# A change to a kernel

A Trainium2 kernel in Tile for eight cores. Each change is traced through the code before it is run; then its result is given, and at the end why.

## The inputs

From the reference program:

~~~python
kernel_name = 'mk_recurrent_d1_jaxref_r4_8e75fa'
~~~

The reference program's inputs, by name, type and shape, before any split over the cores:

~~~text
L0_attn_x: bfloat16 [8, 1024, 256]
L0_attn_Wq: bfloat16 [256, 256]
L0_attn_Wk: bfloat16 [256, 256]
L0_attn_Wv: bfloat16 [256, 256]
L0_attn_Wo: bfloat16 [256, 256]
L0_attn_rel_emb: bfloat16 [32, 16]
L0_ffn_router_weight: bfloat16 [8, 256]
L0_ffn_gate_up_proj: bfloat16 [8, 512, 256]
L0_ffn_down_proj: bfloat16 [8, 256, 256]
~~~

## The kernel

This version passes the check below. Lines that stand in the diff are not repeated here, as marked.

~~~python
import numpy as np
import ml_dtypes
from math import log
import concourse.bass as bass
# ... lines 5 to 16 stand in the diff
    return {
        "L0_attn_x": (MESH, None, None),
        "L0_ffn_gate_up_proj": (MESH, None, None),
        "L0_ffn_down_proj": (MESH, None, None),
    }
def _rope_table():
    inv = 1.0 / 10000.0 ** (np.arange(0, HD, 2, dtype=np.float32) / HD)
    fr = np.outer(np.arange(S, dtype=np.float32), inv)
    emb = np.concatenate([fr, fr], -1)
    blk = np.concatenate([np.cos(emb).T, np.sin(emb).T], 0)
    return np.tile(blk, (4, 1)).astype(np.float32)
def _buckets():
    rp = np.arange(256)
    large = 16 + (np.log(np.maximum(rp.astype(np.float32), 1.0) / np.float32(16)) / np.float32(log(8)) * np.float32(16)).astype(np.int32)
    return np.where(rp < 16, rp, np.minimum(large, 31))
def _bias_onehot():
    b = _buckets()
    o = np.zeros((33, 384), np.float32)
    for j in range(383):
        d = j - 127
        if d < 0:
            o[32, j] = 1.0
        else:
            o[b[d], j] += 1.0
            o[31, j] -= 1.0
    return o
# ... lines 43 to 85 stand in the diff
        VA = kp.tile([128, NT, H, 17], BF, name="VA")
        EB = kp.tile([128, H, 256], BF, name="EB")
        wall = kp.tile([128, 8, 1536], BF, name="wall")
# ... lines 89 to 274 stand in the diff
~~~

## The check

Each version is built for the chip and then run in the instruction-level simulator with its race detector on. The run must end, and the outputs must be finite and agree with the reference within bounds. A version can fail by a data race, a semaphore race, a deadlock, NaN or inf, wrong values, a read of memory that it has not written, or a refusal by the build. The simulator fills memory that was never written with NaN and refuses most reads of bytes that still belong to an earlier tile. Tile gives a tile its slot at its first write; tiles of one tag take their slots in the order in which the code first writes them, while other ready work may be reordered; a deadlock over slots is found when the kernel is built.

## Change 1, to the kernel above

~~~diff
--- before.py
+++ after.py
@@ -5,12 +5,16 @@
 from concourse import mybir
 F32 = mybir.dt.float32
 BF = mybir.dt.bfloat16
+I32 = mybir.dt.int32
+U32 = mybir.dt.uint32
 ACT = mybir.ActivationFunctionType
 ALU = mybir.AluOpType
 AX = mybir.AxisListType
 BFN = ml_dtypes.bfloat16
 S, D, H, HD, E, F = 1024, 256, 16, 16, 8, 256
 NT = S // 128
+NSL = 23
+RW = 260
 MESH = ("core_a", "core_b", "hbm")
 GROUP = [list(range(8))]
 def input_shard_spec():
@@ -43,43 +47,79 @@
 def _dupsum():
     r = np.arange(128)
     return ((r[:, None] // 32 == r[None] // 32) & (r[:, None] % 16 == r[None] % 16)).astype(np.float32)
+def _bf_consts():
+    i = np.eye(128, dtype=np.float32)
+    u = np.triu(np.ones((128, 128), np.float32), 1)
+    return np.concatenate([i, i[::-1], _dupsum(), u, np.ones((128, 128), np.float32)], 1).astype(BFN)
+def _row_ids():
+    t = np.arange(NT)[None, :, None] * 128 + np.arange(128)[:, None, None]
+    return (t + 1024 * np.arange(2)[None, None, :]).astype(np.int32)
+def _small_consts():
+    e = np.arange(8, dtype=np.float32)
+    t = np.arange(24, dtype=np.float32)
+    return np.tile(np.concatenate([e, t])[None], (128, 1)).astype(np.float32)
 def kernel(tc, ins, outs):
     nc = tc.nc
     x = ins["L0_attn_x"]
     out = outs[0]
-    c_id = nc.inline_tensor(np.eye(128, dtype=np.float32).astype(BFN), name="c_ident")
-    c_flip = nc.inline_tensor(np.eye(128, dtype=np.float32)[::-1].astype(BFN), name="c_flip")
+    c_bf = nc.inline_tensor(_bf_consts(), name="c_bf")
     c_rope = nc.inline_tensor(_rope_table(), name="c_rope")
     c_oh = nc.inline_tensor(_bias_onehot().astype(BFN), name="c_bias_onehot")
-    c_dup = nc.inline_tensor(_dupsum().astype(BFN), name="c_dupsum")
+    c_rid = nc.inline_tensor(_row_ids().reshape(128, 16), name="c_rid")
+    c_sm = nc.inline_tensor(_small_consts(), name="c_small")
     eb_dram = nc.dram_tensor("eb_scratch", [16, 384], BF)
-    with tc.sbuf_pool(name="const", bufs=1) as cp, tc.sbuf_pool(name="keep", bufs=1) as kp:
+    xg_d = nc.dram_tensor("xg_scratch", [NSL * 128, RW], BF)
+    y_d = nc.dram_tensor("y_scratch", [2 * S, D], BF)
+    with (
+        tc.sbuf_pool(name="const", bufs=1) as cp,
+        tc.sbuf_pool(name="keep", bufs=1) as kp,
+        tc.sbuf_pool(name="tmp", bufs=2) as tp,
+        tc.psum_pool(name="psS", bufs=2) as pS,
+        tc.psum_pool(name="psA", bufs=1) as pA,
+        tc.psum_pool(name="psM", bufs=3) as pM,
+    ):
+        def misc(dt=F32):
+            t = pM.tile([128, 512], F32, tag="m")
+            return t if dt == F32 else t[:].bitcast(BF)
         xb = kp.tile([128, NT, D], BF, name="xb")
-        nc.sync.dma_start(out=xb[:], in_=x[0].rearrange("(t p) d -> p t d", p=128))
-        ident = cp.tile([128, 128], BF, name="ident")
-        nc.scalar.dma_start(out=ident[:], in_=c_id[:, :])
-        flip = cp.tile([128, 128], BF, name="flip")
-        nc.scalar.dma_start(out=flip[:], in_=c_flip[:, :])
+        xr = x[0].rearrange("(t p) d -> p t d", p=128)
+        nc.sync.dma_start(out=xb[:, 0:4, :], in_=xr[:, 0:4, :])
+        nc.scalar.dma_start(out=xb[:, 4:8, :], in_=xr[:, 4:8, :])
+        cbf = cp.tile([128, 640], BF, name="cbf")
+        nc.sync.dma_start(out=cbf[:], in_=c_bf[:, :])
+        ident, flip, dup, utri, ones = (cbf[:, i * 128:(i + 1) * 128] for i in range(5))
         wraw = {}
         for nm in ("Wq", "Wk", "Wv", "Wo"):
-            w = cp.tile([128, 2, D], BF, name="w_" + nm)
-            (nc.scalar if nm in ("Wq", "Wv") else nc.sync).dma_start(out=w[:], in_=ins["L0_attn_" + nm][:, :].rearrange("(b p) n -> p b n", p=128))
-            wraw[nm] = w
+            wraw[nm] = cp.tile([128, 2, D], BF, name="w_" + nm)
+        def loadw(eng, nm):
+            eng.dma_start(out=wraw[nm][:], in_=ins["L0_attn_" + nm][:, :].rearrange("(b p) n -> p b n", p=128))
+        gu = cp.tile([128, 4, D], BF, name="gu")
+        nc.sync.dma_start(out=gu[:], in_=ins["L0_ffn_gate_up_proj"][0].rearrange("(b p) d -> p b d", p=128))
+        dn = cp.tile([128, 2, F], BF, name="dn")
+        nc.scalar.dma_start(out=dn[:], in_=ins["L0_ffn_down_proj"][0].rearrange("(b p) d -> p b d", p=128))
+        rw = cp.tile([E, D], BF, name="rw")
+        nc.scalar.dma_start(out=rw[:], in_=ins["L0_ffn_router_weight"][:, :])
+        loadw(nc.sync, "Wq")
+        loadw(nc.scalar, "Wk")
         rope = cp.tile([128, S], F32, name="rope")
         nc.sync.dma_start(out=rope[:], in_=c_rope[:, :])
-        dup = cp.tile([128, 128], BF, name="dup")
-        nc.scalar.dma_start(out=dup[:], in_=c_dup[:, :])
         oh = cp.tile([33, 384], BF, name="oh")
         nc.scalar.dma_start(out=oh[:], in_=c_oh[:, :])
         rel = cp.tile([33, H], BF, name="rel")
         nc.vector.memset(rel[:], -30000.0)
         nc.scalar.dma_start(out=rel[0:32, :], in_=ins["L0_attn_rel_emb"][:, :])
-        rw = cp.tile([E, D], BF, name="rw")
-        nc.scalar.dma_start(out=rw[:], in_=ins["L0_ffn_router_weight"][:, :])
-        gu = cp.tile([128, 4, D], BF, name="gu")
-        nc.sync.dma_start(out=gu[:], in_=ins["L0_ffn_gate_up_proj"][0].rearrange("(b p) d -> p b d", p=128))
-        dn = cp.tile([128, 2, F], BF, name="dn")
-        nc.sync.dma_start(out=dn[:], in_=ins["L0_ffn_down_proj"][0].rearrange("(b p) d -> p b d", p=128))
+        loadw(nc.sync, "Wv")
+        sm = cp.tile([128, 32], F32, name="sm")
+        nc.sync.dma_start(out=sm[:], in_=c_sm[:, :])
+        xn = kp.tile([128, NT, 2, RW], BF, name="xn")
+        rid = cp.tile([128, 16], I32, name="rid")
+        nc.sync.dma_start(out=rid[:], in_=c_rid[:, :])
+        loadw(nc.sync, "Wo")
+        fill = kp.tile([128, RW], BF, name="fill")
+        nc.gpsimd.memset(fill[:], 2.0)
+        nc.scalar.dma_start(out=xg_d[:, :].rearrange("(s p) d -> p s d", p=128), in_=fill[:].unsqueeze(1).to_broadcast([128, NSL, RW]))
+        for t in range(NT):
+            nc.gpsimd.tensor_copy(xn[:, t, :, 256:258].bitcast(I32), rid[:, 2 * t:2 * t + 2].unsqueeze(2))
         xnT = kp.tile([128, 2, S], BF, name="xnT")
         QT = [kp.tile([128, S], BF, name="QT%d" % g) for g in range(4)]
         KT = [kp.tile([128, S], BF, name="KT%d" % g) for g in range(4)]
@@ -89,186 +129,258 @@
         G = kp.tile([128, NT, D], F32, name="G")
         ctx = kp.tile([128, NT, D], BF, name="ctx")
         ymine = kp.tile([128, NT, D], BF, name="ymine")
-        with tc.psum_pool(name="ps1", bufs=2) as pp, tc.sbuf_pool(name="tmp1", bufs=2) as tp:
-            wmine = kp.tile([128, 1536], BF, name="wmine")
-            for db in range(2):
-                pt = pp.tile([128, 512], BF, tag="ptw")
-                for fb in range(4):
-                    nc.tensor.transpose(pt[:, fb * 128:(fb + 1) * 128], gu[:, fb, db * 128:(db + 1) * 128], ident[:])
-                nc.vector.tensor_copy(wmine[:, db * 512:(db + 1) * 512], pt[:])
-            pt = pp.tile([128, 512], BF, tag="ptw")
-            for fb in range(2):
-                for hb in range(2):
-                    nc.tensor.transpose(pt[:, fb * 256 + hb * 128: fb * 256 + hb * 128 + 128], dn[:, hb, fb * 128:(fb + 1) * 128], ident[:])
-            nc.vector.tensor_copy(wmine[:, 1024:1536], pt[:])
-            with tc.collective(replica_groups=GROUP, shared_outs=[wall[:]], sems=1) as cc:
-                (recv,) = cc.sems
-                cc.remote_dma_broadcast_einops(wall[:], wmine[:], remote_sem=recv, repeat="R p f -> S p R f")
-                cc.wait_inc(recv, 16, acquire=[wall[:]])
-            pb = pp.tile([128, 512], F32, tag="pa")
-            nc.tensor.matmul(pb[0:16, 0:384], lhsT=rel[:], rhs=oh[:], start=True, stop=True)
-            eb0 = tp.tile([16, 384], BF, name="eb0")
-            nc.scalar.activation(eb0[:], pb[0:16, 0:384], ACT.Exp)
-            nc.sync.dma_start(out=eb_dram[:, :], in_=eb0[:])
-            ebr = tp.tile([128, H, 256], BF, name="ebr", bufs=1)
-            nc.sync.dma_start(out=ebr[:], in_=bass.AP(eb_dram, 0, [[1, 128], [384, 16], [1, 256]]))
-            for h in range(0, H, 2):
-                pe = pp.tile([128, 512], F32, tag="pa")
-                nc.tensor.matmul(pe[:], lhsT=flip[:], rhs=ebr[:, h:h + 2, :].rearrange("p h c -> p (h c)"), start=True, stop=True)
-                nc.vector.tensor_copy(EB[:, h:h + 2, :].rearrange("p h c -> p (h c)"), pe[:])
-            st = tp.tile([128, NT, 6], F32, name="st")
-            mv = tp.tile([128, NT, 2], F32, name="mv")
-            for t in range(NT):
+        st = tp.tile([128, NT, 6], F32, name="st", bufs=1)
+        mv = tp.tile([128, NT, 2], F32, name="mv", bufs=1)
+        ve = tp.tile([128, NT], F32, name="ve", bufs=1)
+        mh = tp.tile([128, NT], F32, name="mh", bufs=1)
+        rstd = tp.tile([128, NT], F32, name="rstd", bufs=1)
+        nc.gpsimd.memset(mh[:], -0.5)
+        for hf in range(2):
+            ts = slice(4 * hf, 4 * hf + 4)
+            for t in range(4 * hf, 4 * hf + 4):
                 nc.vector.bn_stats(st[:, t, :], xb[:, t, :])
                 nc.vector.bn_aggr(mv[:, t, :], st[:, t, :])
-            ve = tp.tile([128, NT], F32, name="ve")
-            nc.vector.tensor_scalar(ve[:], mv[:, :, 1], 1e-5, None, ALU.add)
-            mh = tp.tile([128, NT], F32, name="mh")
-            nc.gpsimd.memset(mh[:], -0.5)
-            rstd = tp.tile([128, NT], F32, name="rstd")
-            nc.gpsimd.tensor_tensor(rstd[:], ve[:], mh[:], ALU.pow)
-            xn = tp.tile([128, NT, D], BF, name="xn")
+            nc.vector.tensor_scalar(ve[:, ts], mv[:, ts, 1], 1e-5, None, ALU.add)
+            nc.gpsimd.tensor_tensor(rstd[:, ts], ve[:, ts], mh[:, ts], ALU.pow)
+            for t in range(4 * hf, 4 * hf + 4):
+                nc.vector.tensor_scalar(xn[:, t, 0, 0:256], xb[:, t, :], mv[:, t, 0:1], rstd[:, t:t + 1], ALU.subtract, ALU.mult)
+                nc.gpsimd.tensor_copy(xn[:, t, 1, 0:256], xn[:, t, 0, 0:256])
+            for db in range(2):
+                px = misc(BF)
+                for i in range(4):
+                    nc.tensor.transpose(px[:, i * 128:(i + 1) * 128], xn[:, 4 * hf + i, 0, db * 128:(db + 1) * 128], ident)
+                nc.vector.tensor_copy(xnT[:, db, hf * 512:hf * 512 + 512], px[:, 0:512])
+        prt = misc(BF)
+        rwT = tp.tile([128, 2, E], BF, name="rwT", bufs=1)
+        for b in range(2):
+            nc.tensor.transpose(prt[:, b * 8:b * 8 + 8], rw[:, b * 128:(b + 1) * 128], ident[0:8, 0:8])
+        nc.vector.tensor_copy(rwT[:], prt[:, 0:16].rearrange("p (b e) -> p b e", b=2))
+        plg = misc()
+        for t in range(NT):
+            for b in range(2):
+                nc.tensor.matmul(plg[:, t * 8:t * 8 + 8], lhsT=xnT[:, b, t * 128:(t + 1) * 128], rhs=rwT[:, b, :], start=b == 0, stop=b == 1)
+        r1 = lambda shape, dt, nm: tp.tile(shape, dt, name=nm, bufs=1)
+        lg = r1([128, NT, E], F32, "lg")
+        nc.vector.tensor_copy(lg[:], plg[:, 0:64].rearrange("p (t e) -> p t e", t=NT))
+        srt = r1([128, NT, 8], F32, "srt")
+        ix = r1([128, NT, 8], U32, "ix")
+        for t in range(NT):
+            nc.vector.max(srt[:, t, :], lg[:, t, :])
+            nc.vector.max_index(ix[:, t, :], srt[:, t, :], lg[:, t, :])
+        ixf = r1([128, NT, 2], F32, "ixf")
+        nc.vector.tensor_copy(ixf[:], ix[:, :, 0:2])
+        pick = r1([128, NT, 2, E], BF, "pick")
+        nc.vector.tensor_tensor(pick[:].rearrange("p t k e -> p (t k) e"), ixf[:].rearrange("p t k -> p (t k)").unsqueeze(2).to_broadcast([128, 16, 8]),
+                                sm[:, 0:8].unsqueeze(1).to_broadcast([128, 16, 8]), ALU.is_equal)
+        both = r1([128, NT, E], BF, "both")
+        nc.vector.tensor_tensor(both[:], pick[:, :, 0, :], pick[:, :, 1, :], ALU.add)
+        prk = misc()
+        rk = prk[:, 0:72].rearrange("p (t e) -> p t e", e=8)
+        nc.tensor.matmul(rk[:, 0:8, :], lhsT=utri, rhs=both[:], start=True, stop=False, skip_group_check=True)
+        for t in range(NT):
+            nc.tensor.matmul(rk[:, t + 1:9, :], lhsT=ones, rhs=both[:, t, :].unsqueeze(1).to_broadcast([128, 8 - t, E]), start=False, stop=t == NT - 1, skip_group_check=True)
+        ni = r1([128, E], I32, "ni")
+        nc.vector.tensor_scalar(ni[:], rk[:, 8, :], 127.0, None, ALU.add)
+        ns = r1([128, E], I32, "ns")
+        nc.vector.tensor_scalar(ns[:], ni[:], 7, None, ALU.logical_shift_right)
+        nf = r1([128, E], F32, "nf")
+        nc.vector.tensor_copy(nf[:], ns[:])
+        one8 = r1([128, E], F32, "one8")
+        nc.gpsimd.memset(one8[:], 1.0)
+        end = r1([128, E], F32, "end")
+        nc.vector.tensor_tensor_scan(end[:], one8[:], nf[:], 0.0, ALU.mult, ALU.add)
+        beg = r1([128, E], F32, "beg")
+        nc.vector.tensor_tensor(beg[:], end[:], nf[:], ALU.subtract)
+        nc.vector.tensor_scalar(beg[:], beg[:], 128.0, None, ALU.mult)
+        slot = r1([128, NT, E], F32, "slot")
+        nc.vector.tensor_tensor(slot[:], rk[:, 0:8, :], beg[:].unsqueeze(1).to_broadcast([128, NT, E]), ALU.add)
+        sel = r1([128, NT, 2, E], F32, "sel")
+        nc.vector.tensor_tensor(sel[:], pick[:], slot[:].unsqueeze(2).to_broadcast([128, NT, 2, E]), ALU.mult)
+        sid = r1([128, NT, 2], F32, "sid")
+        nc.vector.tensor_reduce(sid[:], sel[:], AX.X, ALU.add)
+        sidx = r1([128, 16], U32, "sidx")
+        nc.vector.tensor_copy(sidx[:], sid[:].rearrange("p t k -> p (t k)"))
+        scat = []
+        for t in range(NT):
+            for k in range(2):
+                i = nc.gpsimd.indirect_dma_start(
+                    out=xg_d[:, :], out_offset=bass.IndirectOffsetOnAxis(ap=sidx[:, 2 * t + k:2 * t + k + 1], axis=0),
+                    in_=xn[:, t, k, :], in_offset=None)
+                for p in scat:
+                    tc.declare_no_dep(i.ins, p.ins, reason="slots are distinct")
+                scat.append(i)
+        cmpt = r1([128, 24, E], F32, "cmpt")
+        nc.vector.tensor_tensor(cmpt[:], end[:].unsqueeze(1).to_broadcast([128, 24, E]), sm[:, 8:32].unsqueeze(2).to_broadcast([128, 24, E]), ALU.is_le)
+        etf = r1([128, 24], F32, "etf")
+        nc.vector.tensor_reduce(etf[:], cmpt[:], AX.X, ALU.add)
+        eti = r1([128, 24], I32, "eti")
+        nc.vector.tensor_scalar(eti[:], etf[:], 7.0, None, ALU.min)
+        dd = r1([128, NT], F32, "dd")
+        nc.vector.tensor_tensor(dd[:], srt[:, :, 1], srt[:, :, 0], ALU.subtract)
+        ee = r1([128, NT], F32, "ee")
+        nc.scalar.activation(ee[:], dd[:], ACT.Exp)
+        wden = r1([128, NT], F32, "wden")
+        nc.vector.tensor_scalar(wden[:], ee[:], 2.0, 2.0, ALU.mult, ALU.add)
+        w1 = kp.tile([128, NT], F32, name="w1")
+        nc.vector.reciprocal(w1[:], wden[:])
+        w2 = kp.tile([128, NT], F32, name="w2")
+        nc.vector.tensor_tensor(w2[:], w1[:], ee[:], ALU.mult)
+        wmine = kp.tile([128, 1536], BF, name="wmine")
+        for db in range(2):
+            pt = misc(BF)
+            for fb in range(4):
+                nc.tensor.transpose(pt[:, fb * 128:(fb + 1) * 128], gu[:, fb, db * 128:(db + 1) * 128], ident)
+            nc.scalar.copy(wmine[:, db * 512:(db + 1) * 512], pt[:, 0:512])
+        pt = misc(BF)
+        for fb in range(2):
+            for hb in range(2):
+                nc.tensor.transpose(pt[:, fb * 256 + hb * 128: fb * 256 + hb * 128 + 128], dn[:, hb, fb * 128:(fb + 1) * 128], ident)
+        nc.scalar.copy(wmine[:, 1024:1536], pt[:, 0:512])
+        with tc.collective(replica_groups=GROUP, shared_outs=[wall[:]], sems=1) as cc:
+            (recv,) = cc.sems
+            cc.remote_dma_broadcast_einops(wall[:], wmine[:], remote_sem=recv, repeat="R p f -> S p R f")
+            cc.wait_inc(recv, 16, acquire=[wall[:]])
+        pb = misc()
+        nc.tensor.matmul(pb[0:16, 0:384], lhsT=rel[:], rhs=oh[:], start=True, stop=True)
+        eb0 = tp.tile([16, 384], BF, name="eb0", bufs=1)
+        nc.scalar.activation(eb0[:], pb[0:16, 0:384], ACT.Exp)
+        nc.sync.dma_start(out=eb_dram[:, :], in_=eb0[:])
+        ebr = tp.tile([128, H, 256], BF, name="ebr", bufs=1)
+        nc.sync.dma_start(out=ebr[:], in_=bass.AP(eb_dram, 0, [[1, 128], [384, 16], [1, 256]]))
+        def padded(nm):
+            wp = cp.tile([128, 2, H, 4, 8], BF, name="p_" + nm)
+            wv = wraw[nm][:].rearrange("p b (h u e) -> p b h u e", h=H, u=2)
+            for b in range(2):
+                nc.gpsimd.tensor_copy(wp[:, b, :, 0:2, :], wv[:, b])
+                nc.gpsimd.tensor_scalar(wp[:, b, :, 2, :], wv[:, b, :, 1, :], -1.0, 0.0, ALU.mult, ALU.add)
+                nc.gpsimd.tensor_copy(wp[:, b, :, 3, :], wv[:, b, :, 0, :])
+            return wp[:].rearrange("p b h u e -> p b (h u e)")
+        wqp, wkp = padded("Wq"), padded("Wk")
+        nc.gpsimd.memset(VA[:, :, :, 16:17], 1.0)
+        def qk(g, n):
+            sl = slice(n * 512, n * 512 + 512)
+            pq = misc()
+            for b in range(2):
+                nc.tensor.matmul(pq[:], lhsT=wqp[:, b, g * 128:(g + 1) * 128], rhs=xnT[:, b, sl], start=b == 0, stop=b == 1)
+            nc.vector.scalar_tensor_tensor(QT[g][:, sl], pq[:], 0.25, rope[:, sl], ALU.mult, ALU.mult)
+            pk = misc()
+            for b in range(2):
+                nc.tensor.matmul(pk[:], lhsT=wkp[:, b, g * 128:(g + 1) * 128], rhs=xnT[:, b, sl], start=b == 0, stop=b == 1)
+            ka = tp.tile([128, 512], BF, name="ka")
+            nc.vector.tensor_tensor(ka[:], pk[:], rope[:, sl], ALU.mult)
+            pd = misc()
+            nc.tensor.matmul(pd[:], lhsT=dup, rhs=ka[:], start=True, stop=True)
+            nc.scalar.copy(KT[g][:, sl], pd[:])
+        def vproj(t):
+            pv = misc()
+            for b in range(2):
+                nc.tensor.matmul(pv[:, 0:256], lhsT=xnT[:, b, t * 128:(t + 1) * 128], rhs=wraw["Wv"][:, b, :], start=b == 0, stop=b == 1)
+            nc.scalar.copy(VA[:, t, :, 0:16], pv[:, 0:256].rearrange("p (h e) -> p h e", h=H))
+        for n in range(2):
+            for t in range(4 * n, 4 * n + 4):
+                vproj(t)
+            for g in range(4):
+                qk(g, n)
+        for h in range(0, H, 2):
+            pe = misc()
+            nc.tensor.matmul(pe[:], lhsT=flip, rhs=ebr[:, h:h + 2, :].rearrange("p h c -> p (h c)"), start=True, stop=True)
+            nc.vector.tensor_copy(EB[:, h:h + 2, :].rearrange("p h c -> p (h c)"), pe[:])
+        yscat = []
+        with tc.high_priority(offset=0):
+            for pr in range(12):
+                nn = min(2, NSL - 2 * pr)
+                xgs = tp.tile([128, 2, RW], BF, tag="xgs", bufs=3)
+                nc.sync.dma_start(out=xgs[:, 0:nn, :], in_=xg_d[256 * pr:256 * pr + 128 * nn, :].rearrange("(s p) d -> p s d", p=128))
+                pt = misc(BF)
+                for i in range(nn):
+                    for db in range(2):
+                        nc.tensor.transpose(pt[:, (2 * i + db) * 128:(2 * i + db) * 128 + 128], xgs[:, i, db * 128:(db + 1) * 128], ident)
+                xgT = tp.tile([128, 4, 128], BF, tag="xgT", bufs=2)
+                nc.vector.tensor_copy(xgT[:, 0:2 * nn, :], pt[:, 0:256 * nn].rearrange("p (i q) -> p i q", q=128))
+                py = misc()
+                ysb = tp.tile([128, 2, D], BF, tag="ysb", bufs=3)
+                for i in range(nn):
+                    ti = 2 * pr + i
+                    wst = tp.tile([128, 1536], BF, tag="wst", bufs=3)
+                    er = nc.sync.value_load(eti[0:1, ti:ti + 1], min_val=0, max_val=7)
+                    nc.sync.dma_start(out=wst[:], in_=wall[:, bass.ds(er, 1), :].rearrange("p o f -> p (o f)"))
+                    pg = misc()
+                    for fb in range(4):
+                        for b in range(2):
+                            nc.tensor.matmul(pg[:, fb * 128:(fb + 1) * 128], lhsT=wst[:, b * 512 + fb * 128: b * 512 + fb * 128 + 128], rhs=xgT[:, 2 * i + b, :], start=b == 0, stop=b == 1)
+                    th = tp.tile([128, 256], BF, tag="th", bufs=2)
+                    nc.scalar.activation(th[:], pg[:, 0:256], ACT.Tanh, scale=0.5)
+                    ga = tp.tile([128, 256], F32, tag="ga", bufs=2)
+                    nc.vector.scalar_tensor_tensor(ga[:], th[:], 1.0, pg[:, 0:256], ALU.add, ALU.mult)
+                    hT = tp.tile([128, 2, 128], BF, tag="hT", bufs=2)
+                    nc.vector.tensor_tensor(hT[:].rearrange("p b q -> p (b q)"), ga[:], pg[:, 256:512], ALU.mult)
+                    for fb in range(2):
+                        nc.tensor.matmul(py[:, 256 * i:256 * i + 256], lhsT=hT[:, fb, :], rhs=wst[:, 1024 + fb * 256:1024 + fb * 256 + 256], start=fb == 0, stop=fb == 1)
+                nc.vector.tensor_copy(ysb[:, 0:nn, :], py[:, 0:256 * nn].rearrange("p (i d) -> p i d", i=nn))
+                for i in range(nn):
+                    w = nc.gpsimd.indirect_dma_start(
+                        out=y_d[:, :], out_offset=bass.IndirectOffsetOnAxis(ap=xgs[:, i, 256:258].bitcast(U32), axis=0),
+                        in_=ysb[:, i, :], in_offset=None, bounds_check=2 * S - 1, oob_is_err=False)
+                    for p in yscat:
+                        tc.declare_no_dep(w.ins, p.ins, reason="rows are distinct")
+                    yscat.append(w)
+            yy = kp.tile([128, 2, NT, D], BF, name="yy")
+            for k in range(2):
+                nc.sync.dma_start(out=yy[:, k], in_=y_d[k * S:(k + 1) * S, :].rearrange("(t p) d -> p t d", p=128))
             for t in range(NT):
-                nc.vector.tensor_scalar(xn[:, t, :], xb[:, t, :], mv[:, t, 0:1], rstd[:, t:t + 1], ALU.subtract, ALU.mult)
-            for db in range(2):
-                px = pp.tile([128, S], BF, tag="px")
-                for t in range(NT):
-                    nc.tensor.transpose(px[:, t * 128:(t + 1) * 128], xn[:, t, db * 128:(db + 1) * 128], ident[:])
-                nc.vector.tensor_copy(xnT[:, db, :], px[:])
-            def padded(nm):
-                wp = cp.tile([128, 2, H, 4, 8], BF, name="p_" + nm)
-                wv = wraw[nm][:].rearrange("p b (h u e) -> p b h u e", h=H, u=2)
+                z1 = tp.tile([128, D], F32, tag="z1")
+                nc.vector.tensor_scalar(z1[:], yy[:, 0, t, :], w1[:, t:t + 1], None, ALU.mult)
+                z = tp.tile([128, D], F32, tag="z")
+                nc.vector.scalar_tensor_tensor(z[:], yy[:, 1, t, :], w2[:, t:t + 1], z1[:], ALU.mult, ALU.add)
+                tz = tp.tile([128, D], F32, tag="tz")
+                nc.scalar.activation(tz[:], z[:], ACT.Tanh, scale=0.5)
+                nc.vector.scalar_tensor_tensor(G[:, t, :], tz[:], 1.0, z[:], ALU.add, ALU.mult)
+        for qb in (1, 0):
+            for g in range(4):
+                acc = pA.tile([128, 4, 4, 17], F32, tag="acc")
+                first = True
+                for kt in range(4 * qb + 4):
+                    q0 = max(kt * 128, qb * 512)
+                    w = qb * 512 + 512 - q0
+                    c0 = q0 - kt * 128
+                    for pr in range(2):
+                        s = pS.tile([128, 2, 512], F32, tag="s")
+                        for jj in range(2):
+                            j = pr * 2 + jj
+                            nc.tensor.matmul(s[:, jj, 0:w], lhsT=KT[g][32 * j:32 * j + 32, kt * 128:(kt + 1) * 128], rhs=QT[g][32 * j:32 * j + 32, q0:q0 + w], start=True, stop=True)
+                        P = tp.tile([128, 2, 512], BF, tag="P", bufs=6)
+                        nc.scalar.activation(P[:, :, 0:w], s[:, :, 0:w], ACT.Exp)
+                        if c0 < 256:
+                            nw = min(256 - c0, w)
+                            h0 = 4 * g + 2 * pr
+                            nc.vector.tensor_tensor(P[:, :, 0:nw], P[:, :, 0:nw], EB[:, h0:h0 + 2, c0:c0 + nw], ALU.mult)
+                        for jj in range(2):
+                            j = pr * 2 + jj
+                            for qt in range(4):
+                                qa = qb * 512 + qt * 128
+                                if qa < q0:
+                                    continue
+                                nc.tensor.matmul(acc[:, qt, j, :], lhsT=P[:, jj, qa - q0: qa - q0 + 128], rhs=VA[:, kt, 4 * g + j, :], start=first, stop=(kt == qb * 4 + qt), skip_group_check=True)
+                                first = False
+                rec = tp.tile([128, 4, 4], F32, tag="rec")
+                nc.vector.reciprocal(rec[:], acc[:, :, :, 16])
+                nc.vector.tensor_tensor(ctx[:, 4 * qb:4 * qb + 4, 64 * g:64 * g + 64].rearrange("p t (j e) -> p t j e", j=4), acc[:, :, :, 0:16], rec[:].unsqueeze(3).to_broadcast([128, 4, 4, 16]), ALU.mult)
+            for qt in range(4):
+                t = qb * 4 + qt
+                pcb = misc(BF)
                 for b in range(2):
-                    nc.gpsimd.tensor_copy(wp[:, b, :, 0:2, :], wv[:, b])
-                    nc.gpsimd.tensor_scalar(wp[:, b, :, 2, :], wv[:, b, :, 1, :], -1.0, 0.0, ALU.mult, ALU.add)
-                    nc.gpsimd.tensor_copy(wp[:, b, :, 3, :], wv[:, b, :, 0, :])
-                return wp[:].rearrange("p b h u e -> p b (h u e)")
-            wqp, wkp = padded("Wq"), padded("Wk")
-            for g in range(4):
-                for n in range(2):
-                    sl = slice(n * 512, n * 512 + 512)
-                    pq = pp.tile([128, 512], F32, tag="pa")
-                    for b in range(2):
-                        nc.tensor.matmul(pq[:], lhsT=wqp[:, b, g * 128:(g + 1) * 128], rhs=xnT[:, b, sl], start=b == 0, stop=b == 1)
-                    nc.vector.scalar_tensor_tensor(QT[g][:, sl], pq[:], 0.25, rope[:, sl], ALU.mult, ALU.mult)
-                    pk = pp.tile([128, 512], F32, tag="pa")
-                    for b in range(2):
-                        nc.tensor.matmul(pk[:], lhsT=wkp[:, b, g * 128:(g + 1) * 128], rhs=xnT[:, b, sl], start=b == 0, stop=b == 1)
-                    ka = tp.tile([128, 512], BF, name="ka")
-                    nc.vector.tensor_tensor(ka[:], pk[:], rope[:, sl], ALU.mult)
-                    pd = pp.tile([128, 512], F32, tag="pd")
-                    nc.tensor.matmul(pd[:], lhsT=dup[:], rhs=ka[:], start=True, stop=True)
-                    nc.scalar.copy(KT[g][:, sl], pd[:])
-            nc.gpsimd.memset(VA[:, :, :, 16:17], 1.0)
-            for t in range(NT):
-                pv = pp.tile([128, 512], F32, tag="pa")
+                    nc.tensor.transpose(pcb[:, b * 128:(b + 1) * 128], ctx[:, t, b * 128:(b + 1) * 128], ident)
+                cT = tp.tile([128, 2, 128], BF, tag="cT")
+                nc.vector.tensor_copy(cT[:], pcb[:, 0:256].rearrange("p (b q) -> p b q", b=2))
+                ps = misc()
                 for b in range(2):
-                    nc.tensor.matmul(pv[:, 0:256], lhsT=xnT[:, b, t * 128:(t + 1) * 128], rhs=wraw["Wv"][:, b, :], start=b == 0, stop=b == 1)
-                nc.scalar.copy(VA[:, t, :, 0:16], pv[:, 0:256].rearrange("p (h e) -> p h e", h=H))
-            prt = pp.tile([128, 512], BF, tag="ptw")
-            rwT = tp.tile([128, 2, E], BF, name="rwT")
-            for b in range(2):
-                nc.tensor.transpose(prt[:, b * 8:b * 8 + 8], rw[:, b * 128:(b + 1) * 128], ident[0:8, 0:8])
-            nc.vector.tensor_copy(rwT[:], prt[:, 0:16].rearrange("p (b e) -> p b e", b=2))
-            plg = pp.tile([128, 512], F32, tag="pa")
-            for t in range(NT):
-                for b in range(2):
-                    nc.tensor.matmul(plg[:, t * 8:t * 8 + 8], lhsT=xnT[:, b, t * 128:(t + 1) * 128], rhs=rwT[:, b, :], start=b == 0, stop=b == 1)
-            lg = tp.tile([128, NT, E], F32, name="lg")
-            nc.vector.tensor_copy(lg[:], plg[:, 0:64].rearrange("p (t e) -> p t e", t=NT))
-            srt = tp.tile([128, NT, 8], F32, name="srt")
-            for t in range(NT):
-                nc.vector.max(srt[:, t, :], lg[:, t, :])
-            mk = tp.tile([128, NT, E], F32, name="mk")
-            nc.vector.tensor_tensor(mk[:], lg[:], srt[:, :, 1:2].to_broadcast([128, NT, E]), ALU.is_ge)
-            dl = tp.tile([128, NT, E], F32, name="dl")
-            nc.vector.tensor_tensor(dl[:], lg[:], srt[:, :, 0:1].to_broadcast([128, NT, E]), ALU.subtract)
-            ex = tp.tile([128, NT, E], F32, name="ex")
-            nc.scalar.activation(ex[:], dl[:], ACT.Exp)
-            wun = tp.tile([128, NT, E], F32, name="wun")
-            nc.vector.tensor_tensor(wun[:], ex[:], mk[:], ALU.mult)
-            sm = tp.tile([128, NT], F32, name="sm")
-            nc.vector.tensor_reduce(sm[:], wun[:], AX.X, ALU.add)
-            rs = tp.tile([128, NT], F32, name="rs")
-            nc.vector.reciprocal(rs[:], sm[:])
-            wgt = kp.tile([128, NT, E], F32, name="wgt")
-            nc.vector.tensor_tensor(wgt[:], wun[:], rs[:].unsqueeze(2).to_broadcast([128, NT, E]), ALU.mult)
-        with tc.psum_pool(name="ps2", bufs=2) as pp, tc.sbuf_pool(name="tmp2", bufs=3) as tp:
-            for tb in range(2):
-                sl = slice(tb * 512, tb * 512 + 512)
-                for e in range(E):
-                    hT = tp.tile([128, 2, 512], BF, tag="hT")
-                    for fb in range(2):
-                        pg = pp.tile([128, 512], F32, tag="pg")
-                        pu = pp.tile([128, 512], F32, tag="pu")
-                        for b in range(2):
-                            nc.tensor.matmul(pg[:], lhsT=wall[:, e, b * 512 + fb * 128: b * 512 + fb * 128 + 128], rhs=xnT[:, b, sl], start=b == 0, stop=b == 1)
-                        for b in range(2):
-                            nc.tensor.matmul(pu[:], lhsT=wall[:, e, b * 512 + 256 + fb * 128: b * 512 + 256 + fb * 128 + 128], rhs=xnT[:, b, sl], start=b == 0, stop=b == 1)
-                        sg = tp.tile([128, 512], F32, tag="sg")
-                        nc.scalar.activation(sg[:], pg[:], ACT.Silu)
-                        nc.vector.tensor_tensor(hT[:, fb, :], sg[:], pu[:], ALU.mult)
-                    for q in range(4):
-                        t = tb * 4 + q
-                        py = pp.tile([128, 256], F32, tag="py")
-                        for fb in range(2):
-                            nc.tensor.matmul(py[:], lhsT=hT[:, fb, q * 128:(q + 1) * 128], rhs=wall[:, e, 1024 + fb * 256: 1024 + fb * 256 + 256], start=fb == 0, stop=fb == 1)
-                        if e == 0:
-                            nc.vector.tensor_scalar(G[:, t, :], py[:], wgt[:, t, e:e + 1], None, ALU.mult)
-                        else:
-                            nc.vector.scalar_tensor_tensor(G[:, t, :], py[:], wgt[:, t, e:e + 1], G[:, t, :], ALU.mult, ALU.add)
-                for q in range(4):
-                    t = tb * 4 + q
-                    nc.scalar.activation(G[:, t, :], G[:, t, :], ACT.Silu)
-        with tc.psum_pool(name="ps3", bufs=1) as pp, tc.sbuf_pool(name="tmp3", bufs=3) as tp:
-            for qb in (0, 1):
-                for g in range(4):
-                    acc = pp.tile([128, 4, 4, 17], F32, tag="acc", bufs=1)
-                    first = True
-                    for kt in range(4 * qb + 4):
-                        q0 = max(kt * 128, qb * 512)
-                        w = qb * 512 + 512 - q0
-                        c0 = q0 - kt * 128
-                        for pr in range(2):
-                            s = pp.tile([128, 2, 512], F32, tag="s", bufs=3)
-                            for jj in range(2):
-                                j = pr * 2 + jj
-                                nc.tensor.matmul(s[:, jj, 0:w], lhsT=KT[g][32 * j:32 * j + 32, kt * 128:(kt + 1) * 128], rhs=QT[g][32 * j:32 * j + 32, q0:q0 + w], start=True, stop=True)
-                            P = tp.tile([128, 2, 512], BF, tag="P", bufs=4)
-                            nc.scalar.activation(P[:, :, 0:w], s[:, :, 0:w], ACT.Exp)
-                            if c0 < 256:
-                                nw = min(256 - c0, w)
-                                h0 = 4 * g + 2 * pr
-                                nc.vector.tensor_tensor(P[:, :, 0:nw], P[:, :, 0:nw], EB[:, h0:h0 + 2, c0:c0 + nw], ALU.mult)
-                            for jj in range(2):
-                                j = pr * 2 + jj
-                                for qt in range(4):
-                                    qa = qb * 512 + qt * 128
-                                    if qa < q0:
-                                        continue
-                                    nc.tensor.matmul(acc[:, qt, j, :], lhsT=P[:, jj, qa - q0: qa - q0 + 128], rhs=VA[:, kt, 4 * g + j, :], start=first, stop=(kt == qb * 4 + qt), skip_group_check=True)
-                                    first = False
-                    rec = tp.tile([128, 4, 4], F32, tag="rec")
-                    nc.vector.reciprocal(rec[:], acc[:, :, :, 16])
-                    nc.vector.tensor_tensor(ctx[:, 4 * qb:4 * qb + 4, 64 * g:64 * g + 64].rearrange("p t (j e) -> p t j e", j=4), acc[:, :, :, 0:16], rec[:].unsqueeze(3).to_broadcast([128, 4, 4, 16]), ALU.mult)
-                for qt in range(4):
-                    t = qb * 4 + qt
-                    pc = pp.tile([128, 512], F32, tag="misc", bufs=1)
-                    pcb = pc[:].bitcast(BF)
-                    for b in range(2):
-                        nc.tensor.transpose(pcb[:, b * 128:(b + 1) * 128], ctx[:, t, b * 128:(b + 1) * 128], ident[:])
-                    cT = tp.tile([128, 2, 128], BF, tag="cT")
-                    nc.vector.tensor_copy(cT[:], pcb[:, 0:256].rearrange("p (b q) -> p b q", b=2))
-                    ps = pp.tile([128, 512], F32, tag="misc", bufs=1)
-                    for b in range(2):
-                        nc.tensor.matmul(ps[:, 0:256], lhsT=cT[:, b, :], rhs=wraw["Wo"][:, b, :], start=b == 0, stop=b == 1)
-                    sg = tp.tile([128, 256], F32, tag="sgf")
-                    nc.vector.tensor_tensor(sg[:], ps[:, 0:256], G[:, t, :], ALU.mult)
-                    nc.vector.tensor_tensor(ymine[:, t, :], sg[:], xb[:, t, :], ALU.add)
-        with tc.sbuf_pool(name="fin", bufs=1) as fp:
-            yall = fp.tile([128, 8, NT * D], BF, name="yall")
-            with tc.collective(replica_groups=GROUP, shared_outs=[yall[:]], sems=1) as cc:
-                (recv,) = cc.sems
-                cc.remote_dma_broadcast_einops(yall[:], ymine[:].rearrange("p t d -> p (t d)"), remote_sem=recv, repeat="R p f -> S p R f")
-                cc.wait_inc(recv, 16, acquire=[yall[:]])
-            nc.sync.dma_start(out=out[:, :, :].rearrange("r (t p) d -> p r t d", p=128), in_=yall[:].rearrange("p r (t d) -> p r t d", t=NT))
+                    nc.tensor.matmul(ps[:, 0:256], lhsT=cT[:, b, :], rhs=wraw["Wo"][:, b, :], start=b == 0, stop=b == 1)
+                sg = tp.tile([128, 256], F32, tag="sgf")
+                nc.vector.scalar_tensor_tensor(sg[:], ps[:, 0:256], 0.5, G[:, t, :], ALU.mult, ALU.mult)
+                nc.vector.tensor_tensor(ymine[:, t, :], sg[:], xb[:, t, :], ALU.add)
+        yall = kp.tile([128, 8, NT * D], BF, name="yall")
+        with tc.collective(replica_groups=GROUP, shared_outs=[yall[:]], sems=1) as cc:
+            (recv,) = cc.sems
+            cc.remote_dma_broadcast_einops(yall[:], ymine[:].rearrange("p t d -> p (t d)"), remote_sem=recv, repeat="R p f -> S p R f")
+            cc.wait_inc(recv, 16, acquire=[yall[:]])
+        nc.sync.dma_start(out=out[:, :, :].rearrange("r (t p) d -> p r t d", p=128), in_=yall[:].rearrange("p r (t d) -> p r t d", t=NT))
~~~

### Trace

1. Hunks, in order.
- Header: `I32`, `U32`, `NSL = 23` and `RW = 260`.
- Constants: identity, flip, dup, triangle and ones are merged into `c_bf`; row ids and small ramps are new. DRAM scratch `xg_d` [2944, 260] and `y_d` [2048, 256] is new.
- Pools: `pS` 2, `pA` 1 and `pM` 3 buffers, with one shared tag `m`; `tp` is open throughout.
- Loads: `xb` comes in two halves. `xn` grows to [128, 8, 2, 260]. `fill` is written to `xg_d`, and row ids are copied into `xn` columns 256:258.
- Body: routing by rank and scatter, a grouped expert loop of 23 slots with a dynamic weight fetch, a scatter to `y_d`, a combine, attention with qb in (1, 0), and `yall` moved to `kp`.

2. PSUM. `s` is [128, 2, 512] fp32, two banks, times 2 is four. `acc` holds 272 fp32, one bank. Tag `m` takes three. The sum is eight banks, which exactly fits.

3. Can tag `m` deadlock? In one pair trip the first writes run `pt`, `pg` of i=0, `py`, `pg` of i=1. `pt` frees after the `xgT` copy, which needs no later `m` tile. At the second `pg`, `py` and the first `pg` may be live, and a third slot is free. In `qk`, `pq`, `pk` and `pd` each drain through an SBUF write. Attention's `pcb` and `ps` follow all the expert tiles, and `s` and `acc` have their own tags. `wst` with three buffers frees after the matmuls of its own trip. No cycle appears.

4. Space, per partition. `kp` holds xb 4096, xn 8320, fill 520, xnT 4096, QT and KT 16384, VA 4352, EB 8192, wall 24576, G 8192, ctx and ymine 8192, wmine 3072, yy 8192, yall 32768 and about 64 of weights, near 131000. `cp` is near 18200. `tp` is near 58000, with P 12288, wst 9216, ebr 8192 and z tiles 6144 the largest. The total is near 207200 at a cautious reading.

5. That total lies close to the usable space of about 208 KiB, so the `kp` list is added again: 4096+8320+520+4096+16384+4352+8192+24576+8192+8192+3072+8192+32768+64 = 131016. `cp`: 1280+4096+2048+1024+512+4096+768+32+128+64+4096 = 18144. `tp` large tiles: 8192+768+2048+3120+2048+3072+9216+1024+2048+1024+6144+12288+128+1024+2048 = 54192. Small `bufs=1` tiles: st 192, mv 64, ve, mh and rstd 96, rwT 32, lg, srt and ix 768, ixf 64, pick 256, both 128, six [128, 8] tiles 192, slot 256, sel 512, sid 64, sidx 64, cmpt 768, etf and eti 192, dd, ee and wden 96: 3744. The sum is 207096, about 5,700 bytes below the limit; padding small tiles to 32 bytes adds far less.

6. Rank matmuls. `rk[:, 0:8, :]` starts with `start=True` over columns 0..63. The Trainium skill's PSUM page says that this clears the bits of the whole bank, so columns 64..71, first touched by t=0 with `start=False`, are overwritten and then accumulated. For t=0 the output is 1:9 with 8 repeats; for t=3 it is 4:9 with 5; for t=7 it is 8:9 with 1. `utri` is strictly upper, so row q counts for p only when q<p. Ranks are distinct per expert, and column 8 is the total.

7. Slot counts. `(n + 127) >> 7` per expert sums to at most 16+7 = 23, equal to `NSL`. `end` is an inclusive scan and `beg` is its start times 128. `end <= t` counts finished experts, capped at 7. The loop runs pr=0 with slots 0,1, pr=5 with 10,11, and pr=11 with nn=1 and slot 22. In range.

8. Do filler rows hit `y_d`? `fill` is bf16 2.0, 0x4000, so the index word is 0x40004000, far above `2 * S - 1`, and `oob_is_err=False` drops it. Real ids are t*128+p and that plus 1024, so each of the 2048 rows is written once, before `yy` reads them. Filler values are finite.

9. Operand legality. `scalar_tensor_tensor(ga, th, 1.0, pg...)` and the `hT` product each have one PSUM input. GpSimd works only on SBUF. `bitcast(I32)` starts at byte 512 of a 520-byte row, aligned. Ids up to 2047 are exact in fp32.

10. Arithmetic. `ga` is 2·silu(g), and `w1` is 0.5/(1+ee), which absorbs the factor. `G` is 2·silu(z), and the final 0.5 absorbs that. These agree with the removed form.

11. Scatter order. `declare_no_dep` drops only pairs of scatters, whose rows are distinct by steps 6 and 7 in `xg_d` and by step 8 in `y_d`. The fill, the scatters and the `xgs` reads touch one DRAM tensor that Tile sees. How the builder carries the fill's edge to later scatters is not printed, and nothing is charged to it.

12. Who writes all of what the scatter reads? The source is `in_=xn[:, t, k, :]`, 260 columns. Writers of `xn`: `xn[:, t, 0, 0:256]` by VectorE, `xn[:, t, 1, 0:256]` by GpSimd, and `xn[:, t, :, 256:258].bitcast(I32)` by GpSimd. That makes columns 0..257. Columns 258 and 259 of every (t, k) have no writer: no memset covers `xn`.

13. Checked by trips: t=0,k=0, t=4,k=1 and t=7,k=1 each read four bytes per partition, at row bytes 516..519, that nothing ever wrote. `xn` is a `kp` tile with one buffer, so these are never-written bytes filled with NaN. The DMA sends them to `xg_d` over the 2.0 placed by `fill`, and `xgs` brings them back.

14. Does any arithmetic consume them? The transposes take columns 0:256 and the index takes 256:258, so outputs would stay finite. The read itself remains, however, on every schedule, in the first scatter after routing. The check names a read of memory that the version has not written as a failure.

15. Weighing. Space, banks, slots, ranks and scaling close. The one certain defect is the 260-column scatter source with only 258 columns written. It is harmless to the numbers, so a simulator that judges only consumed NaN would let the version through. The forecast is a failure at the first `indirect_dma_start` for reading unwritten memory, with real doubt whether a plain copy is charged.

Verdict before the run: it reads memory that it has not written, or goes out of bounds (chance of passing: 42 in 100).

### Result

The version read memory that it had not written, or went out of bounds.

~~~text
concourse.bass_interp.WorkerFailure: Worker process crashed during simulation: 1 (exit code 1), 7 (exit code 1)
Worker 1 raised RuntimeError: Attempt to read data for sbuf tensor xn_139 (id: 19) accessed memory that's partially uninitialized
(The other workers' errors are in this exception's `raised`, and on stderr.)
~~~

## Trying a fix

Steps 12 and 13 found this fault: the partially uninitialized `xn_139` is tile `xn`, whose columns 258 and 259 no line writes before `in_=xn[:, t, k, :]` reads all 260. A repair can write that tail; a memset keeps `RW`, `fill` and `xgs` as they are.

~~~diff
--- before.py
+++ after.py
@@ -118,4 +118,5 @@
         fill = kp.tile([128, RW], BF, name="fill")
         nc.gpsimd.memset(fill[:], 2.0)
+        nc.gpsimd.memset(xn[:, :, :, 258:260], 0.0)
         nc.scalar.dma_start(out=xg_d[:, :].rearrange("(s p) d -> p s d", p=128), in_=fill[:].unsqueeze(1).to_broadcast([128, NSL, RW]))
         for t in range(NT):
~~~

The memset covers the two tail columns of all 16 (t, k) rows, so every scatter source is fully written. It adds no tile, so the space total stands, and it shares no column with another writer of `xn`. The remaining risk lies in what the first fault hid: the scatters with dropped edges, the bounded scatter to `y_d` with filler indices, and the dynamic read of `wall`. A pass is more likely than not. Chance of passing: 72 in 100.

The patched version passed the check.

The run confirms that the unwritten read was the only fault the check finds. It did not test a chip, on which the patched version was not run. The patch removes the read that the check refused: the bytes the scatters copy now have a writer. No later line uses those bytes, so the patch changes no value that the kernel computes and only quiets the check. It gives up no part of the change and costs one more GpSimd instruction, which the scatters wait for. A memset of the whole of `xn` ahead of its other writers would also do, at the price of more order.

## Why change 1 failed

The rule comes from the check and the message: a DMA's read of SBUF bytes that were never written is refused, even when nothing uses those stray bytes. Before the change `xn` was `[128, NT, D]`, all of its columns were written, and only the transposes read it.

On a chip (not run), the code shows the two stray columns feeding nothing: transposes take `0:128` and `128:256`, and the index takes `256:258`. Only the checker objects.

The trace in hindsight. The forecast was right. Steps 12 and 13 decided it by setting the three writers of `xn` against the scatter source. The recounted sums hold: 131016 + 18144 + 54192 + 3744 = 207096, which is about 5,700 below the usable space of about 208 KiB. The bound of 23 slots and the eight PSUM banks hold too. The doubt in step 15, whether a plain copy of unwritten bytes is charged, is settled: it is refused at the read, so the journey through `xg_d` and `xgs` in step 13 did not take place in the failing run. Step 11 rested on the builder's unprinted handling of the fill-to-scatter edge; those same lines are in the patched version, which passed.

To carry over. When a row is packed from data plus an appended field and then moved whole by DMA, add up the columns each writer covers and compare with the row width. Padding that nothing reads later still counts as an unwritten read in this check.
